# A change to a kernel

A Trainium2 kernel in raw Bass. Each change is traced through the code before it is run; then its result is given, and at the end why.

## The inputs

From the reference program:

~~~python
kernel_name = 'mk_recurrent_d2_jaxref_r8_dc5f8d'
~~~

The reference program's inputs, by name, type and shape:

~~~text
L0_attn_x: float32 [2, 1024, 128]
L0_attn_WQ: float32 [128, 128]
L0_attn_WK: float32 [128, 128]
L0_attn_WV: float32 [128, 128]
L0_attn_WO: float32 [128, 128]
L0_ffn_gate: float32 [128, 8]
L0_ffn_experts_w1: float32 [8, 128, 512]
L0_ffn_experts_w2: float32 [8, 512, 128]
L0_ffn_experts_w3: float32 [8, 128, 512]
L1_attn_W_omega: float32 [128, 128]
L1_attn_b_omega: float32 [128]
L1_attn_log_scale: float32 [128]
L1_attn_ln_gamma: float32 [512]
L1_attn_ln_beta: float32 [512]
L1_attn_W1: float32 [256, 512]
L1_attn_b1: float32 [256]
L1_attn_W2: float32 [128, 256]
L1_attn_b2: float32 [128]
L1_ffn_router_w: float32 [128, 8]
L1_ffn_w0_kernel: float32 [8, 128, 688]
L1_ffn_w1_kernel: float32 [8, 128, 688]
L1_ffn_wo_kernel: float32 [8, 688, 128]
~~~

## The kernel

This version passes the check below. Parts that the changes do not touch are left out, as marked.

~~~python
from contextlib import ExitStack
import numpy as np
import concourse.bass as bass
from concourse import mybir
ALU = mybir.AluOpType
ACT = mybir.ActivationFunctionType
F32 = mybir.dt.float32
BF16 = mybir.dt.bfloat16
I32 = mybir.dt.int32
I16 = mybir.dt.int16
AX_X = mybir.AxisListType.X
P = 128
B, S, D = 2, 1024, 128
T = B * S
NT = T // P
H, DK = 16, 8
HG = 4
NG = B * (H // HG)
QT = S // P
E = 8
I0 = 512
NB0 = 2 * T // P + E - 1
XB0, YB0 = 8, 4
XLOOPS = NB0 // XB0
assert NB0 % XB0 == XB0 - 1 and XB0 % YB0 == 0
KR = 9 * DK
# ... lines 27 to 29 left out
HT = 6
TW = 64
HS = [(125 * k, 125 if k < 4 else 124) for k in range(HT - 1)] + [(H1 - TW, TW)]
HD = [slice(0, hn) for _, hn in HS[:-1]] + [slice(0, P)]
HP = [slice(0, hn) for _, hn in HS[:-1]] + [slice(P - TW, P)]
ROW = D + 2
BIG = 3.0e38
EPS = 1e-5
W_META, ID_META = D, D + 1
SCALE = float(DK) ** -0.5
C_ID, C_UP, C_LT, C_SEL, C_K128, C_BLK, C_SLOT, C_DUMP = 0, 128, 256, 384, 392, 408, 448, 576
C_GRP = 608
C_W = 624
TWO_PI = 2.0 * float(np.pi)
# ... lines 44 to 46 left out
ROUND = 12582912.0
PI_DOWN = 3.1415925
HALF_PI = float(np.float32(np.pi / 2))
def heads_of(j, n):
    if n > 256:
        return (j,)
    if n > 128:
        return (j, j + 1) if j % 2 == 0 else ()
    return tuple(range(HG)) if j == 0 else ()
STAGES = [(half, kt) for half in range(2) for kt in range(QT // 2 * half + QT // 2)]
NS = len(STAGES)
def exp_steps(stage):
    half, kt = STAGES[stage]
    heads = [heads_of(j, 512 - max(0, P * kt - 512 * half)) for j in range(HG)]
    return [("exp", stage, h) for h in heads if h]
def max_steps(g, i):
    steps = []
    for j in range(HG):
        for half in range(2 if i >= QT // 2 else 1):
            heads = heads_of(j, min(512, (i + 1) * P - 512 * half))
            if heads:
                steps.append(("p1", g, heads, i, half))
    return steps
def exp_units(stages):
    return sum(len(exp_steps(r)) for r in range(stages))
EXP_UNITS = exp_units(NS)
TALL = 96
CHOICE_STEPS = 13
POSITION_STEPS = 22
SPREAD_BANK = (1, 3, 0, 2)
SCATTER_AT, SCATTER_EVERY = 3 * EXP_UNITS + 20, 3
EXPERTS_AT = (6, 3)
MIDDLE = {2: [("attn_turn", 0)], 4: [("attn_turn", 1)], 7: [("attn_out", 0)], 9: [("attn_out", 1)],
          16: [("combine", 0)], 19: [("combine", 1)], 21: [("gate", 0), ("gate", 1)], 25: [("finish", 0)], 26: [("finish", 1)],
          28: [("norm", 0)], 32: [("norm", 1)], 36: [("x_turn", 0)], 38: [("x_turn", 1)], 41: [("logits1",)]}
MAX_TILES = ((3, 0, 2, 1), (7, 4, 6, 5))
OPENING, LEAD, ROW_DELAY = 22, 40, 3
def maxima_stream():
    steps, due = [], []
    def count(step):
        steps.append(step)
        for d in due:
            d[0] -= 1
        while due and due[0][0] <= 0:
            steps.append(due.pop(0)[1])
# ... lines 92 to 101 left out
def routing_step(k, pair):
    turn, rest = divmod(EXP_UNITS * (k - 1) + pair, 2)
    if k < 1 or not rest:
        return []
    if turn < CHOICE_STEPS:
        return [("choice",)]
    if turn == CHOICE_STEPS + 1:
        return [("counts",)]
    return [("position",)] if CHOICE_STEPS + 2 <= turn < CHOICE_STEPS + 2 + POSITION_STEPS else []
# ... lines 111 to 113 left out
    def maxima(upto):
        part = []
        while place[0] < len(stream) and (place[1] < upto or stream[place[0]][0] not in ("p1", "pad")):
            step = stream[place[0]]
            place[0] += 1
            place[1] += step[0] in ("p1", "pad")
            if step[0] != "pad":
                part.append(step)
        return part
# ... lines 123 to 155 left out
def value_steps(k, r):
    if r % 2 == 0:
        return []
    if r == 1:
        return [("pv", k - 1, NS - 2), ("pv", k - 1, NS - 1), ("evac", k - 1, 1)] if k > 0 else []
    if k == NG:
        return []
    return [("pv", k, r - 3), ("pv", k, r - 2)] + ([("evac", k, 0)] if r - 2 == QT // 2 - 1 else [])
PLANS = all_plans()
def build(nc, x, WQ, WK, WV, WO, gate, w1, w2, w3, WomT, b_om, log_scale, gamma, beta, W1T, b1, W2T, b2,
          router, w0k, w1k, wok, consts, pos_rows, ids, pad_rows, spread_rows, out):
    x_t = x.rearrange("b (n p) d -> p (b n) d", p=P)
    out_t = out.rearrange("b (n p) d -> p (b n) d", p=P)
    qscr = nc.dram_tensor("q_parts", (P, 3, T), BF16, kind="Internal").ap()
    kscr = nc.dram_tensor("k_parts", (P, 3, 3, T), BF16, kind="Internal").ap()
    xs0 = nc.dram_tensor("slots0", (NB0 * P, ROW), F32, kind="Internal").ap()
    dest1 = nc.dram_tensor("dest1", (SLOTS1 + 2 * T, 1), I32, kind="Internal").ap()
    ys = [nc.dram_tensor("results0", (2 * T + NB0 * P, D), F32, kind="Internal").ap(),
          nc.dram_tensor("results1", (2 * T + SLOTS1, D), F32, kind="Internal").ap()]
    with ExitStack() as ctx:
        def sb(name, shape, dt=F32):
            return ctx.enter_context(nc.sbuf_tensor(name, shape, dt))
        def sem(name):
            return ctx.enter_context(nc.semaphore(name))
        C = sb("C", [P, C_W])
# ... lines 181 to 202 left out
        AW, MW = 101 * 256, 66 * 256
        arena = sb("arena", [P, AW + MW])
        def region(at, words, dt=F32):
            a = arena[:, at:at + words]
            return a if dt is F32 else a.bitcast(dt)
        QK = region(0, 12288, BF16).rearrange("p (s j o t) -> p s j o t", s=3, j=HG, o=2)
# ... lines 209 to 214 left out
        V = region(20480, NT * H * 9).rearrange("p (n h d) -> p n h d", n=NT, h=H)
        OT = region(22784, 1024)
        mrow = region(23808, 1024, BF16).rearrange("p (s t) -> p s t", s=2)
        MP = region(24832, 1024, BF16).rearrange("p (s m c) -> p s m c", s=2, m=32)
# ... lines 219 to 239 left out
        ya = region(A2, 2048).rearrange("p (n d) -> p n d", d=D)
        yb = region(A2 + 2048, 2048).rearrange("p (n d) -> p n d", d=D)
        x1 = region(A2 + 4096, 2048).rearrange("p (n d) -> p n d", d=D)
        s_sb = region(A2 + 6144, 2048).rearrange("p (n d) -> p n d", d=D)
# ... lines 244 to 249 left out
        W2T_sb = region(13440, 256).rearrange("p (c o) -> p c o", c=2)
# ... lines 251 to 268 left out
        h1g = region(8192, 4096).rearrange("p (o t) -> p o t", o=2)
        banks = ctx.enter_context(nc.psum_tensor("banks", [P, 8, 512], F32))
        psE = banks[:, 0:4, :].rearrange("p (s a) c -> p s (a c)", s=2)
        psM = banks[:, 4:6, :]
# ... lines 273 to 275 left out
        O = banks[:, 7, :]
        turned_in, mixed = banks[:, 4, 0:P], banks[:, 5, 0:D]
        names = """sum_ps sum_sb ld_const bc_done rows_in half_ready sqrt0_in sqrt0_out ld_spread stacked_done sel_ps sel_a sel_d ld_proj ld_moe0 ld_posr ld_L1 pads_in pads1_in xn_ready xT_ps xT_sb proj_ps
# ... lines 279 to 283 left out
            rb_sb h1_ps h1_pre h1_act h2_ps s1_done out_done dve_chain route_op gates_exp gates_d v_ones
            r_done p2_done mem_set zero_o x2_done wg_ps wg_done el_done sqrt_in sqrt_out
            y1_done disp_ps disp_sb oh_ready dest_in sin_done u1_ps g1_ps hid1_done act1_done gate_zero tail_zero xn1_ready aT0_sb xT0_sb"""
        Z = {n: sem(n) for n in names.split()}
# ... lines 288 to 299 left out
        def chain(eng, name):
            count = [0]
            def link(ins):
                count[0] += 1
                ins.then_inc(Z[name], 1)
                eng.wait_ge(Z[name], count[0])
            return link
        def over_tiles(a):
            return a.unsqueeze(1).to_broadcast([P, NT, E])
        def over_experts(a):
            return a.unsqueeze(2).to_broadcast([P, NT, E])
        @block.sync
        def _(sp):
# ... lines 313 to 322 left out
            for s in range(3):
                for rows_at, o, value in ((slice(KR, P), 0, 0), (slice(KR, TALL), 1, 0), (slice(TALL, P), 1, 2)):
                    sp.dma_start(fill[rows_at, s, :, o, :],
                                 bass.AP(spread_rows.tensor, (3 * HG * DK + value) * 2 * HG * KR,
# ... lines 327 to 330 left out
            def store_parts(b):
                cols = slice(b * S, (b + 1) * S)
                sp.wait_ge(Z["rem_done"], 4 * (b + 1))
                sp.dma_start(qscr[:, :, cols], parts_q[:, :, cols]).then_inc(qk_store[b], 16)
                for a in range(3):
                    sp.dma_start(kscr[:, a, :, cols], parts_k[:, :, cols]).then_inc(qk_store[b], 16)
            def load_group(g):
                b, hq = divmod(g, H // HG)
                slot = g % 3
                if g < 3 or g == H // HG:
                    sp.wait_ge(qk_store[b], 64)
                if g >= 3:
# ... lines 343 to 350 left out
            def load_block(c, j):
                sp.dma_start(xb0[:, c, :], xs0[bass.ds(j * P, P), :]).then_inc(xb_in[c], 16)
# ... lines 353 to 355 left out
            def first_blocks():
                sp.wait_ge(Z["scattered"], 16 * 2 * NT)
                for c in range(XB0):
                    load_block(c, c)
            def later_blocks():
                with sp.Fori(0, XLOOPS - 1) as i:
                    for c in range(XB0):
                        sp.wait_ge(Z["y_done"], XB0 * i + c + 1)
                        load_block(c, XB0 * i + c + XB0)
                for c in range(XB0 - 1):
                    sp.wait_ge(Z["y_done"], XB0 * (XLOOPS - 1) + c + 1)
                    load_block(c, XB0 * XLOOPS + c)
            def load_results():
                sp.wait_ge(Z["y_done"], NB0)
                for c in range(YB0):
                    sp.wait_ge(yb_out[c], 16 * ((NB0 - c + YB0 - 1) // YB0))
                for c in range(2):
                    tiles = slice(8 * c, 8 * c + 8)
                    sp.dma_start(ya[:, tiles, :], ys[0][c * S:(c + 1) * S, :].rearrange("(n p) d -> p n d", p=P)).then_inc(ld_y[c], 16)
                    sp.dma_start(yb[:, tiles, :], ys[0][T + c * S:T + (c + 1) * S, :].rearrange("(n p) d -> p n d", p=P)).then_inc(ld_y[c], 16)
                sp.dma_start(x1, x_t).then_inc(Z["ld_posr"], 16)
            for g in range(NG):
                if g == EXPERTS_AT[0] + 1:
# ... lines 379 to 409 left out
            sp.dma_start(vecs[:, 2:6], gamma.rearrange("(c p) -> p c", p=P), allow_slow_non_contiguous=True).then_inc(Z["ld_L1"], 16)
            sp.dma_start(vecs[:, 6:10], beta.rearrange("(c p) -> p c", p=P), allow_slow_non_contiguous=True).then_inc(Z["ld_L1"], 16)
            sp.dma_start(vecs[:, 10:12], b1.rearrange("(c p) -> p c", p=P), allow_slow_non_contiguous=True).then_inc(Z["ld_L1"], 16)
            sp.wait_ge(Z["f_done"], 2)
            sp.dma_start(pscale, bass.AP(pos_rows.tensor, 0, [[0, P], [1, S]])).then_inc(Z["ld_L1"], 16)
            sp.dma_start(rpos, bass.AP(pos_rows.tensor, S, [[0, P], [1, S]])).then_inc(Z["ld_L1"], 16)
            sp.dma_start(iota, bass.AP(pos_rows.tensor, 2 * S, [[0, P], [1, 512]])).then_inc(Z["ld_L1"], 16)
            sp.dma_start(W2T_sb, W2T.rearrange("(c p) o -> p c o", p=P)).then_inc(Z["ld_L1"], 16)
            sp.dma_start(b2_sb, bass.AP(b2.tensor, 0, [[0, P], [1, D]])).then_inc(Z["ld_L1"], 16)
            def load_expert(e):
                s = e % 2
                if e >= 2:
                    sp.wait_ge(Z["g1_ps"], HT * (e - 1))
                sp.dma_start(ew[s][0], w0k[e, :, :]).then_inc(w_in[s], 16)
                sp.dma_start(ew[s][1][:, TW:H1], w1k[e, :, 0:H1 - TW]).then_inc(w_in[s], 16)
                sp.dma_start(ew[s][1][:, 0:TW], w1k[e, :, H1 - TW:H1]).then_inc(w_in[s], 16)
                if e >= 2:
                    sp.wait_ge(Z["ew_free"], e - 1)
                sp.dma_start(ew[s][2][0:125, 0:4, :],
                             wok[e, 0:500, :].rearrange("(k p) m -> p k m", p=125)).then_inc(wo_in[s], 16)
                sp.dma_start(ew[s][2][0:124, 4, :], wok[e, 500:H1 - TW, :]).then_inc(wo_in[s], 16)
                sp.dma_start(ew[s][2][P - TW:P, 5, :], wok[e, H1 - TW:H1, :]).then_inc(wo_in[s], 16)
            for e in range(E):
                load_expert(e)
                if e == 3:
                    sp.wait_ge(Z["scattered"], 16 * 4 * NT)
                    sp.dma_start(dest, dest1[0:SLOTS1, :].rearrange("(p j) o -> p (j o)", p=P)).then_inc(Z["dest_in"], 16)
            for s in range(4):
                sp.wait_ge(y1_out[s], 64 * (E // 4))
            for c in range(2):
                tiles = slice(8 * c, 8 * c + 8)
                sp.dma_start(ya[:, tiles, :], ys[1][c * S:(c + 1) * S, :].rearrange("(n p) d -> p n d", p=P)).then_inc(ld_y1[c], 16)
                sp.dma_start(yb[:, tiles, :], ys[1][T + c * S:T + (c + 1) * S, :].rearrange("(n p) d -> p n d", p=P)).then_inc(ld_y1[c], 16)
            for c in range(4):
                sp.wait_ge(Z["x2_done"], c + 1)
                sp.dma_start(out_t[:, 4 * c:4 * c + 4, :], x1[:, 4 * c:4 * c + 4, :]).then_inc(Z["out_done"], 16)
            sp.wait_ge(Z["out_done"], 64)
        @block.gpsimd
        def _(pool):
            pool.memset(V, 1.0).then_inc(Z["v_ones"], 1)
            pool.memset(mpart[:, :, :], -BIG).then_inc(Z["mem_set"], 1)
            pool.memset(MP, 0.0).then_inc(Z["mem_set"], 1)
            def scatter_rows():
                for a in range(2):
                    for n in range(NT):
                        pool.wait_ge(Z["e_ready"], SCATTER_AT + SCATTER_EVERY * (NT * a + n))
                        pool.indirect_dma_start(xs0, bass.IndirectOffsetOnAxis(ap=posn[:, a, n:n + 1], axis=0),
                                                rows[a][:, n, :], None).then_inc(Z["scattered"], 16)
            def scatter_destinations():
                for a in range(2):
                    pool.wait_ge(Z["routed"], 2 + a)
                    for n in range(NT):
                        if NT * a + n >= 4:
                            pool.wait_ge(Z["hid1_done"], (2 * (NT * a + n) - 4) // 3)
                        pool.indirect_dma_start(dest1, bass.IndirectOffsetOnAxis(ap=posn[:, a, n:n + 1], axis=0),
                                                idt[:, NT * a + n:NT * a + n + 1], None).then_inc(Z["scattered"], 16)
            pool.wait_ge(Z["pads_in"], 16)
            pool.wait_ge(Z["routed"], 1)
            pool.wait_ge(Z["rows_ready"], 1)
            scatter_rows()
            def scatter_results(c, j):
                pool.wait_ge(Z["y_done"], j + 1)
                pool.nop(nofuse=True)
                pool.indirect_dma_start(ys[0], bass.IndirectOffsetOnAxis(ap=yb0[:, c, ID_META:ROW].bitcast(I32), axis=0),
                                        yb0[:, c, 0:D], None).then_inc(yb_out[c], 16)
            with pool.Fori(0, NB0 // YB0) as i:
                for c in range(YB0):
                    scatter_results(c, YB0 * i + c)
            for j in range(NB0 // YB0 * YB0, NB0):
                scatter_results(j % YB0, j)
            pool.wait_ge(Z["pads1_in"], 32)
            pool.wait_ge(Z["pv_done"], NG * NS)
            for s in range(2):
                pool.memset(ew[s][2][0:P - TW, 5, :], 0.0)
            pool.wait_ge(Z["disp_ps"], G1)
            for s in range(2):
                ins = pool.memset(hT1[0:P - TW, s, 5, :], 0.0)
            ins.then_inc(Z["tail_zero"], 1)
            scatter_destinations()
            pool.wait_ge(Z["dest_in"], 16)
            for e in range(E):
                pool.wait_ge(Z["y1_done"], e + 1)
                for m in range(4):
                    pool.indirect_dma_start(
                        ys[1], bass.IndirectOffsetOnAxis(ap=dest[:, 4 * e + m:4 * e + m + 1], axis=0),
                        yb1[:, e % 4, m, :], None).then_inc(y1_out[e % 4], 16)
        @block.scalar
        def _(act):
            def sqrt_of(times):
                tiles = (slice(0, QT), slice(QT, NT), slice(0, NT))[times - 1]
                act.wait_ge(Z["sqrt_in"], times)
                act.activation(rstd[:, 1, tiles], rstd[:, 0, tiles], ACT.Sqrt).then_inc(Z["sqrt_out"], 1)
# ... lines 502 to 505 left out
            def spread_out(copy, u):
                w, half, j = u // 2 % 2, u % 2, u // 4
                act.wait_ge(Z["sel_ps"], u + 1)
                return copy(QK[0:KR, 0, j, w, 512 * half:512 * half + 512], banks[0:KR, SPREAD_BANK[u % 4], :])
            def across_copy(c):
                act.wait_ge(Z["xT_ps"], c + 1)
                act.copy(xnT[:, 512 * c:512 * c + 512], psM[:, 0, :]).then_inc(Z["xT_sb"], 1)
            across_copy(0)
            for c in range(4):
                cols = slice(512 * c, 512 * c + 512)
                for v in (2 * c, 2 * c + 1):
                    part = (parts_q, parts_k)[v % 2]
# ... lines 518 to 526 left out
                act.copy(V[:, 4 * c:4 * c + 4, :, 0:DK],
                         psM[:, 1, :].rearrange("p (n h d) -> p n h d", n=4, h=H)).then_inc(Z["v_sb"], 1)
            for u in range(0, 4 * HG, 2):
                spread_out(act.copy, u).then_inc(Z["sel_a"], 1)
# ... lines 531 to 538 left out
            def x_copy(c, j):
                act.wait_ge(Z["a_ps"], j + 1)
                if not isinstance(j, int) or j >= 2:
                    act.wait_ge(Z["u_ps"], j - 1)
                act.copy(xT0[:, c % 2, :], turned_in).then_inc(Z["a_sb"], 1)
            def silu(c, j):
                act.wait_ge(Z["g_ps"], j + 1)
                if not isinstance(j, int) or j >= 2:
                    act.wait_ge(Z["hid_done"], j - 1)
                act.activation(sg0[:, c % 2, :], psE[:, c % 2, 0:512], ACT.Silu).then_inc(Z["sg_done"], 1)
            w3_of = [act.alloc_register(f"w3_of{c}") for c in range(2)]
            def gather_w3(c, j):
                if not isinstance(j, int) or j >= 2:
                    act.wait_ge(Z["u_ps"], j - 1)
                act.reg_load(w3_of[c % 2], blk_e[0:1, bass.ds(j, 1)])
                e = act.snap(w3_of[c % 2], min_val=0, max_val=E - 1)
                act.copy(w_now[:, c % 2, 1, :], w3_sb[:, bass.ds(e * 512, 512)]).then_inc(Z["w3_now"], 1)
# ... lines 556 to 570 left out
            def gate_half(times, c):
                act.wait_ge(Z["f_done"], 2 * times + c + 1)
                act.activation(ya[:, 8 * c:8 * c + 8, :], ya[:, 8 * c:8 * c + 8, :], ACT.Silu).then_inc(Z["gated"], 1)
            act.wait_ge(qk_store[0], 64)
            act.wait_ge(qk_store[1], 64)
# ... lines 576 to 604 left out
            for c in range(2, 4):
                act.wait_ge(Z["aT_ps"], c - 1)
                act.copy(attnT[:, 512 * c:512 * c + 512], psM[:, c % 2, :]).then_inc(Z["aT_sb"], 1)
            for c in range(2, 4):
                act.wait_ge(Z["s_ps"], c - 1)
                act.copy(s_sb[:, 4 * c:4 * c + 4, :], psM[:, c % 2, :].rearrange("p (n d) -> p n d", d=D)).then_inc(Z["s_done"], 1)
            act.wait_ge(Z["ld_L1"], 16 * 12)
            act.activation(vecs[:, 12:13], vecs[:, 1:2], ACT.Exp).then_inc(Z["el_done"], 1)
            sqrt_of(2)
            for c in range(2, 4):
                act.wait_ge(Z["xT_ps"], 3 + c)
                act.copy(xnT[:, 512 * c:512 * c + 512], psM[:, c % 2, :]).then_inc(Z["xT_sb"], 1)
            act.wait_ge(Z["gates_d"], 2)
            act.activation(rt[:, 1, :, :], rt[:, 1, :, :], ACT.Exp).then_inc(Z["gates_exp"], 1)
            for g in range(G1):
                act.wait_ge(Z["disp_ps"], g + 1)
                act.copy(XT1[:, :, g, :], psM[:, g % 2, :].rearrange("p (e c) -> p e c", e=E)).then_inc(Z["disp_sb"], 1)
            def gelu1(e, k):
                act.wait_ge(Z["g1_ps"], HT * e + k + 1)
                if not isinstance(e, int) or HT * e + k >= 2:
                    act.wait_ge(Z["hid1_done"], HT * e + k - 1)
                act.activation(act1[HP[k], k % 2, :], psE[0:HS[k][1], k % 2, 0:512],
                               ACT.Gelu_apprx_tanh).then_inc(Z["act1_done"], 1)
# ... lines 628 to 663 left out
        def _(dve):
            link = chain(dve, "dve_chain")
            def norm_moments(b):
                for n in range(QT * b, QT * b + QT):
                    ins = dve.bn_stats(stat[:, n, :], x1[:, n, :])
                link(ins)
                for n in range(QT * b, QT * b + QT):
                    ins = dve.bn_aggr(mv[:, n, :], stat[:, n, :])
                link(ins)
                tiles = slice(QT * b, QT * b + QT)
                dve.tensor_scalar(rstd[:, 0, tiles], mv[:, tiles, 1], EPS, None, ALU.add).then_inc(Z["sqrt_in"], 1)
            def norm_rows(b):
                dve.wait_ge(Z["sqrt_out"], b + 1)
                refine(slice(QT * b, QT * b + QT))
                dve.wait_ge(Z["scattered"], 32 * NT)
                dve.wait_ge(Z["rows_ready"], 1)
                for n in range(QT * b, QT * b + QT):
                    ins = dve.tensor_scalar(xn[:, n, :], x1[:, n, :], mv[:, n, 0:1], rstd[:, 2, n:n + 1],
                                            ALU.subtract, ALU.mult)
                ins.then_inc(Z["xn1_ready"], 1)
            def root(var, times):
                dve.tensor_scalar(rstd[:, 0, :], var, EPS, None, ALU.add).then_inc(Z["sqrt_in"], 1)
                dve.wait_ge(Z["sqrt_out"], times)
                refine(slice(0, NT))
            def refine(tiles):
                var, sq, inv, t = (rstd[:, i, tiles] for i in range(4))
                link(dve.reciprocal(inv, sq))
                link(dve.tensor_tensor(t, inv, inv, ALU.mult))
                link(dve.tensor_tensor(t, t, var, ALU.mult))
                link(dve.tensor_scalar(t, t, -0.5, 1.5, ALU.mult, ALU.add))
                link(dve.tensor_tensor(inv, inv, t, ALU.mult))
            def first_max(values, best, onehot, t1, t2):
                link(dve.tensor_reduce(best, values, AX_X, ALU.max))
                link(dve.tensor_tensor(t1, values, over_experts(best), ALU.is_equal))
                link(dve.tensor_tensor(t1, t1, over_tiles(C[:, C_SEL:C_SEL + E]), ALU.mult))
                link(dve.tensor_reduce(t2, t1, AX_X, ALU.max))
                link(dve.tensor_tensor(onehot, t1, over_experts(t2), ALU.is_equal))
            def picked(dst, onehot, values, t):
                link(dve.tensor_tensor(t, onehot, values, ALU.mult))
                link(dve.tensor_reduce(dst, t, AX_X, ALU.add))
            R = [rt[:, i, :, :] for i in range(11)]
# ... lines 705 to 710 left out
            def moments(b):
                tiles = slice(QT * b, QT * b + QT)
                dve.wait_ge(ld_x[b], 16)
                for n in range(QT * b, QT * b + QT):
                    ins = dve.bn_stats(stat[:, n, :], x_in[:, n, :])
                link(ins)
                for n in range(QT * b, QT * b + QT):
                    ins = dve.bn_aggr(mv[:, n, :], stat[:, n, :])
                link(ins)
                dve.tensor_scalar(rstd[:, 0, tiles], mv[:, tiles, 1], EPS, None, ALU.add).then_inc(Z["sqrt0_in"], 1)
            def normalised(b):
                tiles = slice(QT * b, QT * b + QT)
                dve.wait_ge(Z["sqrt0_out"], b + 1)
                refine(tiles)
                for n in range(QT * b, QT * b + QT):
                    ins = dve.tensor_scalar(xn[:, n, :], x_in[:, n, :], mv[:, n, 0:1], rstd[:, 2, n:n + 1],
                                            ALU.subtract, ALU.mult)
                return ins
# ... lines 729 to 767 left out
            def begin(ins):
                begun[0] += 1
                ins.then_inc(Z["route_op"], 1)
            def after():
                dve.wait_ge(Z["route_op"], begun[0])
            def first_max_steps(values, best, onehot, t1, t2):
                yield begin(dve.tensor_reduce(best, values, AX_X, ALU.max))
                after()
                yield begin(dve.tensor_tensor(t1, values, over_experts(best), ALU.is_equal))
                after()
                yield begin(dve.tensor_tensor(t1, t1, over_tiles(C[:, C_SEL:C_SEL + E]), ALU.mult))
                after()
                yield begin(dve.tensor_reduce(t2, t1, AX_X, ALU.max))
                after()
                yield begin(dve.tensor_tensor(onehot, t1, over_experts(t2), ALU.is_equal))
                after()
            def picked_steps(dst, onehot, t):
                yield begin(dve.tensor_tensor(t, onehot, R[5], ALU.mult))
                after()
                yield begin(dve.tensor_reduce(dst, t, AX_X, ALU.add))
                after()
            def choice0():
                yield from first_max_steps(R[0], r_[0], R[2], R[4], r_[4])
                yield begin(dve.scalar_tensor_tensor(R[1], R[2], -BIG, R[0], ALU.mult, ALU.add))
                after()
                yield from first_max_steps(R[1], r_[1], R[3], R[4], r_[4])
                yield dve.tensor_tensor(sel_b[:, 0, :, :], R[2], R[3], ALU.add).then_inc(Z["selb_ready"], 1)
                yield dve.tensor_tensor(r_[2], r_[1], r_[0], ALU.subtract).then_inc(Z["gates_d"], 1)
# ... lines 796 to 841 left out
            def hidden(c, j):
                dve.wait_ge(Z["sg_done"], j + 1)
                dve.wait_ge(Z["u_ps"], j + 1)
                if not isinstance(j, int) or j >= 2:
                    dve.wait_ge(Z["y_ps"], j - 1)
                dve.tensor_tensor(hT0[:, c % 2, :], psE[:, c % 2, 512:1024], sg0[:, c % 2, :],
                                  ALU.mult).then_inc(Z["hid_done"], 1)
            def result(c, j, uses):
                dve.wait_ge(Z["y_ps"], j + 1)
                if not isinstance(uses, int) or uses:
                    dve.wait_ge(yb_out[c % YB0], 16 * uses)
                xb, yb = xb0[:, c % XB0, :], yb0[:, c % YB0, :]
                dve.tensor_scalar(yb[:, 0:D], mixed, xb[:, W_META:ID_META], None, ALU.mult)
                dve.tensor_copy(yb[:, ID_META:ROW].bitcast(I32), xb[:, ID_META:ROW].bitcast(I32)).then_inc(Z["y_done"], 1)
            w1_of = [dve.alloc_register(f"w1_of{c}") for c in range(2)]
            def gather_w1(c, j):
                if not isinstance(j, int) or j >= 2:
                    dve.wait_ge(Z["u_ps"], j - 1)
                dve.reg_load(w1_of[c % 2], blk_e[0:1, bass.ds(j, 1)])
                e = dve.snap(w1_of[c % 2], min_val=0, max_val=E - 1)
                dve.tensor_copy(w_now[:, c % 2, 0, :], w1_sb[:, bass.ds(e * 512, 512)]).then_inc(Z["w1_now"], 1)
# ... lines 863 to 884 left out
            def combine(sem_, value, c):
                tiles = slice(8 * c, 8 * c + 8)
                dve.wait_ge(sem_, value)
                dve.tensor_tensor(ya[:, tiles, :], ya[:, tiles, :], yb[:, tiles, :], ALU.add).then_inc(Z["f_done"], 1)
            def finish(layer, c):
                tiles = slice(4 * c, 4 * c + 4)
                dve.wait_ge(Z["gated"], 2 * layer + c // 2 + 1)
                link(dve.tensor_tensor(ya[:, tiles, :], ya[:, tiles, :], s_sb[:, tiles, :], ALU.mult))
                return dve.tensor_tensor(x1[:, tiles, :], x1[:, tiles, :], ya[:, tiles, :], ALU.add)
# ... lines 894 to 896 left out
            def unit_ready():
                dve.wait_ge(Z["m_ready"], unit + 1)
                return ring_m[unit % 4]
            for k in range(-1, NG + 1):
                for step in PLANS[k]:
# ... lines 902 to 974 left out
                    elif step[0] == "attn_out":
                        c = step[1]
                        dve.tensor_copy(s_sb[:, 4 * c:4 * c + 4, :], unit_ready().rearrange("p (n d) -> p n d", d=D)).then_inc(Z["m_free"], 1)
                        unit += 1
                    elif step[0] == "finish":
# ... lines 980 to 1031 left out
            def pair(a):
                return a.rearrange("p (g i) e -> p g i e", i=2)
# ... lines 1034 to 1070 left out
            def summed_half(c, t, b):
                cols = slice(S * b, S * b + S)
                link(dve.tensor_tensor_scan(t[:, cols], ones_f[:, 0:1].to_broadcast([P, S]), ctxT[:, c, cols], 0.0, ALU.mult, ALU.add))
            def averaged(t):
                tv = t.rearrange("p (b t) -> p b t", b=B)
                link(dve.tensor_tensor(tv, tv, rpos.unsqueeze(1).to_broadcast([P, B, S]), ALU.mult))
            def phase_half(b):
                cols = slice(S * b, S * b + S)
                dve.wait_ge(Z["om_done"], 4)
                link(dve.tensor_tensor_scan(tmpB[:, cols], ones_f[:, 0:1].to_broadcast([P, S]), tmpA[:, cols], 0.0, ALU.mult, ALU.add))
            def phase_less(w):
                link(dve.scalar_tensor_tensor(tmpB, tmpA, -w, tmpB, ALU.mult, ALU.add))
            def first_layer_centred():
                dve.wait_ge(Z["wg_ps"], 1)
                for c in range(4):
                    ins = dve.tensor_tensor(W1g[:, c, :], W1g[:, c, :], psO[:, 512:768], ALU.subtract)
                ins.then_inc(Z["wg_done"], 1)
            def recurrence(e, k):
# ... lines 1089 to 1131 left out
                elif (e, k) == (6, 1):
                    link(dve.tensor_tensor(s_sb, xn, b2_sb.unsqueeze(1).to_broadcast([P, NT, D]), ALU.add))
            def context_norm():
                dve.wait_ge(Z["st_ps"], 1)
                for a in range(2):
                    ins = dve.tensor_copy(r_[a].rearrange("p (c n) -> p c n", c=4),
                                          psO[:, 512 * a:512 * a + 512].rearrange("p (n c r) -> p c n r", n=4, c=4)[:, :, :, 0])
                link(ins)
                link(dve.tensor_tensor(r_[2], r_[0], r_[0], ALU.mult))
                link(dve.tensor_tensor(r_[3], r_[1], r_[2], ALU.subtract))
                root(r_[3], 3)
                for n in range(NT):
                    ins = dve.tensor_scalar(sinT[:, P * n:P * n + P], ident, rstd[:, 2, n:n + 1], None, ALU.mult)
                ins.then_inc(Z["rb_diag"], 1)
            def hidden1(s, e, k):
                dve.wait_ge(Z["act1_done"], HT * e + k + 1)
                if k < HT - 1:
                    dve.wait_ge(Z["u1_ps"], (HT - 1) * e + k + 1)
                if not isinstance(e, int) or e >= 2:
                    dve.wait_ge(Z["ew_free"], e - 1)
                at = 0 if k == HT - 1 else 512
                dve.tensor_tensor(hT1[HP[k], s, k, :], psE[HP[k], k % 2, at:at + 512], act1[HP[k], k % 2, :],
                                  ALU.mult).then_inc(Z["hid1_done"], 1)
            def result1(e):
                dve.wait_ge(Z["ew_free"], e + 1)
                if e >= 4:
                    dve.wait_ge(y1_out[e % 4], 64 * (e // 4))
                dve.tensor_copy(yb1[:, e % 4, :, :], psM[:, e % 2, :].rearrange("p (m d) -> p m d", m=4)).then_inc(Z["y1_done"], 1)
            for e in range(E):
                for k in range(HT):
                    hidden1(e % 2, e, k)
                    recurrence(e, k)
                    if k == 1 and e:
                        result1(e - 1)
            result1(E - 1)
            context_norm()
            def scaled(u):
                c, o = divmod(u, 2)
                cols = slice(512 * c, 512 * c + 512)
                dve.wait_ge(Z["h1_ps"], u + 1)
                dve.wait_ge(Z["rb_sb"], c + 1)
                dve.tensor_tensor(h1g[:, o, cols], psE[:, u % 2, 0:512], cosT[:, cols], ALU.mult).then_inc(Z["h1_pre"], 1)
            def attended(c):
                dve.wait_ge(Z["h2_ps"], c + 1)
                tiles = slice(4 * c, 4 * c + 4)
                dve.tensor_tensor(s_sb[:, tiles, :], psM[:, c % 2, :].rearrange("p (n d) -> p n d", d=D),
                                  s_sb[:, tiles, :], ALU.add).then_inc(Z["s1_done"], 1)
                dve.wait_ge(Z["s1_done"], c + 1)
            def weighted(c):
                tiles = slice(8 * c, 8 * c + 8)
                dve.wait_ge(ld_y1[c], 32)
                for a, y in enumerate((ya, yb)):
                    ins = dve.tensor_tensor(y[:, tiles, :], y[:, tiles, :],
                                            rows[a][:, tiles, W_META:ID_META].to_broadcast([P, 8, D]), ALU.mult)
                link(ins)
                combine(ld_y1[c], 32, c)
            for c in range(4):
                scaled(2 * c)
                scaled(2 * c + 1)
                if c:
                    attended(c - 1)
                if c == 2:
                    weighted(0)
                    weighted(1)
            for c in range(3):
                finish(1, c).then_inc(Z["x2_done"], 1)
            attended(3)
            finish(1, 3).then_inc(Z["x2_done"], 1)
        @block.tensor
        def _(pe):
            def across(n, dst):
                return pe.transpose(dst, xn[:, n, :], ident)
            pe.wait_ge(Z["ld_const"], 32)
            pe.wait_ge(Z["ld_proj"], 64)
            pe.wait_ge(Z["half_ready"], 1)
            def across_chunk(c):
                if c == 2:
                    pe.wait_ge(Z["xn_ready"], 1)
                for n in range(4):
                    ins = across(4 * c + n, psM[:, 0, P * n:P * n + P])
                ins.then_inc(Z["xT_ps"], 1)
            across_chunk(0)
            for c in range(4):
                cols = slice(512 * c, 512 * c + 512)
                pe.wait_ge(Z["xT_sb"], c + 1)
                for v in (2 * c, 2 * c + 1):
                    if v >= 2:
                        pe.wait_ge(Z["r_done"], v - 1)
                    pe.matmul(psE[:, v % 2, 0:512], wqkv[:, v % 2, :], xnT[:, cols], start=True, stop=True).then_inc(Z["proj_ps"], 1)
                if c < 3:
                    across_chunk(c + 1)
                if c:
                    pe.wait_ge(Z["v_sb"], c)
                for n in range(4):
                    ins = pe.matmul(psM[:, 1, P * n:P * n + P], xnT[:, 512 * c + P * n:512 * c + P * n + P], wqkv[:, 2, :],
                                    start=True, stop=True)
                ins.then_inc(Z["v_ps"], 1)
            def counts(l, n, ps):
                pe.wait_ge(Z["selb_ready"], l + 1)
                chosen = sel_b[:, 0:n // 128, :, :].rearrange("p a n e -> p (a n e)")
                pe.matmul(ps[:, 0:n], before_b, chosen, start=True, stop=True)
                pe.matmul(ps[:, 256:256 + n], ones_b, chosen, start=True, stop=True).then_inc(Z["pre_ps"], 1)
# ... lines 1234 to 1249 left out
            def turn_in(c, j, uses):
                pe.wait_ge(xb_in[c % XB0], 16 * uses)
                if not isinstance(j, int) or j >= 1:
                    pe.wait_ge(Z["a_sb"], j)
                pe.transpose(turned_in, xb0[:, c % XB0, 0:D], ident).then_inc(Z["a_ps"], 1)
            expert = [pe.alloc_register(f"expert{c}") for c in range(4)]
            def read_expert(c, j):
                pe.reg_load(expert[c % 4], blk_e[0:1, bass.ds(j, 1)])
            def up(c, j, last=False):
                pe.wait_ge(Z["a_sb"], j + 1)
                for w, (gathered, drained, done) in enumerate((("w1_now", "sg_done", "g_ps"), ("w3_now", "hid_done", "u_ps"))):
                    pe.wait_ge(Z[gathered], j + 1)
                    if not isinstance(j, int) or j >= 2:
                        pe.wait_ge(Z[drained], j - 1)
                    for k in range(4):
                        ins = pe.matmul(psE[:, c % 2, 512 * w + P * k:512 * w + P * k + P], w_now[:, c % 2, w, P * k:P * k + P],
                                        xT0[:, c % 2, :], start=True, stop=True)
                    ins.then_inc(Z[done], 1)
                if not last:
                    read_expert(c + 1, j + 1)
            def down(c, j):
                e = pe.snap(expert[c % 4], min_val=0, max_val=E - 1)
                pe.wait_ge(Z["hid_done"], j + 1)
                if not isinstance(j, int) or j >= 1:
                    pe.wait_ge(Z["y_done"], j)
                for k in range(4):
                    ins = pe.matmul(mixed, hT0[:, c % 2, P * k:P * k + P],
                                    w2_sb[:, bass.ds(e * 512 + k * P, P)], start=(k == 0), stop=(k == 3))
                ins.then_inc(Z["y_ps"], 1)
# ... lines 1279 to 1302 left out
            def unit_free():
                if unit >= 4:
                    pe.wait_ge(Z["m_free"], unit - 3)
                return ring_m[unit % 4]
            pe.wait_ge(Z["rows_in"], 16 * 9)
            for k in range(-1, NG + 1):
                for step in PLANS[k]:
                    if step[0] == "exp":
# ... lines 1311 to 1313 left out
                        n = 512 * half + 512 - q
                        if kt == 0 and heads[0] == 0:
                            pe.wait_ge(mrow_in[half], 64 * (k + 1))
                        if e >= 3:
                            pe.wait_ge(Z["e_free"], e - 2)
                        for at, j in enumerate(heads):
                            ins = pe.matmul(ring_e[e % 3][:, at * n:at * n + n], QK[:, slot, j, 1, P * kt:P * kt + P],
                                            QK[:, slot, j, 0, q:q + n], start=True, stop=kt // 4 != half)
# ... lines 1322 to 1325 left out
                    elif step[0] == "p1":
# ... lines 1327 to 1333 left out
                        ps = unit_free()
                        for at, j in enumerate(heads):
                            ins = pe.matmul(ps[:, at * n:at * n + n], QK[0:TALL, slot, j, 0, P * i:P * i + P],
                                            QK[0:TALL, slot, j, 1, 512 * half:512 * half + n], start=True, stop=len(heads) == 1)
# ... lines 1338 to 1425 left out
            for c in range(2, 4):
                for n in range(4):
                    ins = pe.transpose(psM[:, c % 2, P * n:P * n + P], attn[:, 4 * c + n, :], ident)
                ins.then_inc(Z["aT_ps"], 1)
            for c in range(2, 4):
                pe.wait_ge(Z["aT_sb"], 2)
                for n in range(4):
                    q = P * (4 * c + n)
                    ins = pe.matmul(psM[:, c % 2, P * n:P * n + P], attnT[:, q:q + P], wo_sb, start=True, stop=True)
                ins.then_inc(Z["s_ps"], 1)
            pe.wait_ge(Z["ld_L1"], 16 * 12)
# ... lines 1437 to 1442 left out
            for c in range(2, 4):
                for n in range(4):
                    ins = across(4 * c + n, psM[:, c % 2, P * n:P * n + P])
                ins.then_inc(Z["xT_ps"], 1)
            pe.wait_ge(Z["xT_sb"], 6)
            for n in range(QT, NT):
                ins = pe.matmul(psE[:, 0, E * (n - QT):E * (n - QT) + E], xnT[:, P * n:P * n + P], gate_sb[:, 1, 0:E], start=True, stop=True)
            ins.then_inc(Z["lg_ps"], 1)
            counts(1, 256, psM[:, 1, :])
            pe.wait_ge(Z["ld_L1"], 16 * 12)
            for c in range(4):
# ... lines 1454 to 1460 left out
            for g in range(G1):
# ... lines 1462 to 1464 left out
                for i in range(2):
                    ins = pe.matmul(psM[:, g % 2, :], xn[:, 2 * g + i, :], oh[:, (2 * g + i) % 8, :], start=(i == 0), stop=(i == 1))
                ins.then_inc(Z["disp_ps"], 1)
            pe.wait_ge(Z["om_done"], 4)
            def up1(s, e, k, uses):
                h0, hn = HS[k]
                if k == 0:
                    pe.wait_ge(w_in[s], 48 * uses)
                if e == 0 and k == 0:
                    pe.wait_ge(Z["disp_sb"], G1)
                if not isinstance(e, int) or HT * e + k >= 2:
                    pe.wait_ge(Z["act1_done"], HT * e + k - 1)
                if k == 1 and e:
                    pe.wait_ge(Z["hid1_done"], HT * e)
                if k == HT - 1:
                    pe.matmul(psE[:, k % 2, 0:512], up_tail[s], XT1[:, e, :, :], start=True, stop=True).then_inc(Z["g1_ps"], 1)
                    return
                pe.matmul(psE[0:hn, k % 2, 0:512], ew[s][0][:, h0:h0 + hn], XT1[:, e, :, :], start=True, stop=True).then_inc(Z["g1_ps"], 1)
                if not isinstance(e, int) or HT * e + k >= 2:
                    pe.wait_ge(Z["hid1_done"], HT * e + k - 1)
                pe.matmul(psE[0:hn, k % 2, 512:1024], ew[s][1][:, TW + h0:TW + h0 + hn], XT1[:, e, :, :], start=True, stop=True).then_inc(Z["u1_ps"], 1)
            def down1(s, e):
                pe.wait_ge(wo_in[s], 48 * (e // 2 + 1))
                pe.wait_ge(Z["hid1_done"], HT * (e + 1))
                if e >= 2:
                    pe.wait_ge(Z["y1_done"], e - 1)
                if e == 0:
                    pe.wait_ge(Z["tail_zero"], 1)
                for m in range(4):
                    for k in range(HT):
                        ins = pe.matmul(psM[:, e % 2, P * m:P * m + P], hT1[HD[k], s, k, P * m:P * m + P], ew[s][2][HD[k], k, :],
                                        start=(k == 0), stop=(k == HT - 1))
                ins.then_inc(Z["ew_free"], 1)
            def moments(a, src):
                pe.wait_ge(*((Z["ctx_ready"], 2) if a == 0 else (Z["sq_done"], 4)))
                for f in range(4):
                    for c in range(4):
                        ins = pe.matmul(psO[32 * c:32 * c + 32, 512 * a:512 * a + 512], ones_d[:, 0:32], src[f][:, 512 * c:512 * c + 512],
                                        start=(f == 0), stop=(f == 3))
                ins.then_inc(Z["sum_ps"], 1)
            for e in range(E):
                for k in range(HT):
                    up1(e % 2, e, k, e // 2 + 1)
                    if k == 1 and e:
                        down1((e - 1) % 2, e - 1)
                if e == E - 2:
                    pe.wait_ge(Z["wg_done"], 1)
                    moments(0, [ctxT[:, c, :] for c in range(4)])
            moments(1, [tmpA, tmpB, cosT, sinT])
            down1(1, E - 1)
            for a in range(2):
                pe.wait_ge(Z["sum_sb"], a + 1)
                for n in range(4):
                    ins = pe.transpose(psO[:, 512 * a + P * n:512 * a + P * n + P], sums[:, a, P * n:P * n + P], ident)
            ins.then_inc(Z["st_ps"], 1)
            def spread_scales():
                pe.wait_ge(Z["rb_diag"], 1)
                for c in range(4):
                    if c >= 2:
                        pe.wait_ge(Z["rb_sb"], c - 1)
                    pe.matmul(psO[:, 512 * (c % 2):512 * (c % 2) + 512], ones_f[:, :], sinT[:, 512 * c:512 * c + 512],
                              start=True, stop=True).then_inc(Z["rb_ps"], 1)
            def layer_1(u):
                c, o = divmod(u, 2)
                if u >= 2:
                    pe.wait_ge(Z["h1_pre"], u - 1)
                for f in range(4):
                    ins = pe.matmul(psE[:, u % 2, 0:512], W1g[:, f, P * o:P * o + P], ctxT[:, f, 512 * c:512 * c + 512],
                                    start=(f == 0), stop=(f == 3))
                ins.then_inc(Z["h1_ps"], 1)
            def layer_2(c):
                pe.wait_ge(Z["h1_act"], 2 * c + 2)
                if c >= 2:
                    pe.wait_ge(Z["s1_done"], c - 1)
                for n in range(4):
                    q = P * (4 * c + n)
                    for o in range(2):
                        ins = pe.matmul(psM[:, c % 2, P * n:P * n + P], h1g[:, o, q:q + P], W2T_sb[:, o, :], start=(o == 0), stop=(o == 1))
                ins.then_inc(Z["h2_ps"], 1)
            for c in range(4):
                layer_1(2 * c)
                layer_1(2 * c + 1)
                if c == 0:
                    spread_scales()
                    pe.wait_ge(Z["y1_done"], E)
                if c:
                    layer_2(c - 1)
            layer_2(3)
_INS = ["L0_attn_x", "L0_attn_WQ", "L0_attn_WK", "L0_attn_WV", "L0_attn_WO", "L0_ffn_gate", "L0_ffn_experts_w1",
        "L0_ffn_experts_w2", "L0_ffn_experts_w3", "L1_attn_W_omega", "L1_attn_b_omega", "L1_attn_log_scale",
        "L1_attn_ln_gamma", "L1_attn_ln_beta", "L1_attn_W1", "L1_attn_b1", "L1_attn_W2", "L1_attn_b2",
        "L1_ffn_router_w", "L1_ffn_w0_kernel", "L1_ffn_w1_kernel", "L1_ffn_wo_kernel"]
_TURNED = {"L1_attn_W_omega", "L1_attn_W1", "L1_attn_W2"}
def shape_constants():
    p = np.arange(P)
    n = np.arange(NT)
    c = np.zeros((P, C_W), np.float32)
    c[:, C_ID:C_ID + P] = np.eye(P)
    c[:, C_UP:C_UP + P] = np.where(p[None, :] > p[:, None], -BIG, 0.0)
    c[:, C_LT:C_LT + P] = p[:, None] < p[None, :]
    c[:, C_SEL:C_SEL + E] = E - np.arange(E)
    c[:, C_K128:C_K128 + 16] = P * np.arange(16)
    c[:, C_BLK:C_BLK + NB0] = np.arange(NB0)
    slot = np.arange(E)[None, :] * C1 + 1 + 0 * n[:, None]
    c[:, C_SLOT:C_SLOT + NT * E] = slot.reshape(-1)[None, :]
    for a in range(2):
        c[:, C_DUMP + NT * a:C_DUMP + NT * (a + 1)] = SLOTS1 + a * T + n[None, :] * P + p[:, None]
    g = n * G1 // NT
    c[:, C_GRP:C_GRP + NT] = (g % 2) * 2048 + g // 2 - 1.0 / 16.0
    t = np.arange(1, S + 1, dtype=np.float64)
    pos = np.stack([1.0 / np.sqrt(t), 1.0 / t, t]).astype(np.float32)
    ids = np.concatenate([n[None, :] * P + p[:, None], T + n[None, :] * P + p[:, None],
# ... lines 1577 to 1588 left out
def kernel(**inputs):
# ... lines 1590 to 1595 left out
    def give(name, a):
        a = _np.ascontiguousarray(a)
        arrays[f"in_{name}_dram"] = a
        args[name] = nc.dram_tensor(f"in_{name}_dram", a.shape, _mybir.dt.from_np(a.dtype), kind="ExternalInput").ap()
# ... lines 1600 to 1604 left out
    out = nc.dram_tensor("out_0_dram", (B, S, D), _mybir.dt.float32, kind="ExternalOutput").ap()
# ... lines 1606 to 1611 left out
~~~

## The check

Each version is built for the chip and then run in the instruction-level simulator with its race detector on. The run must end, and the outputs must be finite and agree with the reference within bounds. A version can fail by a data race, a semaphore race, a deadlock, NaN or inf, wrong values, a read of memory that it has not written, or a refusal by the build. The simulator fills memory that was never written with NaN and refuses most reads of bytes that still belong to an earlier tile.

## Change 1, to the kernel above

~~~diff
--- before.py
+++ after.py
@@ -440,10 +440,10 @@
                 tiles = slice(8 * c, 8 * c + 8)
                 sp.dma_start(ya[:, tiles, :], ys[1][c * S:(c + 1) * S, :].rearrange("(n p) d -> p n d", p=P)).then_inc(ld_y1[c], 16)
                 sp.dma_start(yb[:, tiles, :], ys[1][T + c * S:T + (c + 1) * S, :].rearrange("(n p) d -> p n d", p=P)).then_inc(ld_y1[c], 16)
-            for c in range(4):
-                sp.wait_ge(Z["x2_done"], c + 1)
-                sp.dma_start(out_t[:, 4 * c:4 * c + 4, :], x1[:, 4 * c:4 * c + 4, :]).then_inc(Z["out_done"], 16)
-            sp.wait_ge(Z["out_done"], 64)
+            for i, (t0, t1) in enumerate(((0, 4), (4, 8), (8, 12), (12, 14), (14, 16))):
+                sp.wait_ge(Z["x2_done"], i + 1)
+                sp.dma_start(out_t[:, t0:t1, :], x1[:, t0:t1, :]).then_inc(Z["out_done"], 16)
+            sp.wait_ge(Z["out_done"], 16 * 5)
         @block.gpsimd
         def _(pool):
             pool.memset(V, 1.0).then_inc(Z["v_ones"], 1)
@@ -1185,18 +1185,29 @@
                                             rows[a][:, tiles, W_META:ID_META].to_broadcast([P, 8, D]), ALU.mult)
                 link(ins)
                 combine(ld_y1[c], 32, c)
-            for c in range(4):
-                scaled(2 * c)
-                scaled(2 * c + 1)
-                if c:
-                    attended(c - 1)
-                if c == 2:
-                    weighted(0)
-                    weighted(1)
-            for c in range(3):
+            def last_half(i):
+                tiles = slice(12 + 2 * i, 14 + 2 * i)
+                dve.wait_ge(Z["h2_ps"], 4 + i)
+                link(dve.tensor_tensor(s_sb[:, tiles, :], psM[:, 1 - i, 256 * i:256 * i + 256].rearrange("p (n d) -> p n d", d=D),
+                                       s_sb[:, tiles, :], ALU.add))
+                link(dve.tensor_tensor(ya[:, tiles, :], ya[:, tiles, :], s_sb[:, tiles, :], ALU.mult))
+                dve.tensor_tensor(x1[:, tiles, :], x1[:, tiles, :], ya[:, tiles, :], ALU.add).then_inc(Z["x2_done"], 1)
+            for u in range(4):
+                scaled(u)
+            weighted(0)
+            attended(0)
+            scaled(4)
+            weighted(1)
+            scaled(5)
+            attended(1)
+            scaled(6)
+            for c in range(2):
                 finish(1, c).then_inc(Z["x2_done"], 1)
-            attended(3)
-            finish(1, 3).then_inc(Z["x2_done"], 1)
+            scaled(7)
+            attended(2)
+            finish(1, 2).then_inc(Z["x2_done"], 1)
+            for i in range(2):
+                last_half(i)
         @block.tensor
         def _(pe):
             def across(n, dst):
@@ -1539,8 +1550,11 @@
                 for n in range(4):
                     q = P * (4 * c + n)
                     for o in range(2):
-                        ins = pe.matmul(psM[:, c % 2, P * n:P * n + P], h1g[:, o, q:q + P], W2T_sb[:, o, :], start=(o == 0), stop=(o == 1))
-                ins.then_inc(Z["h2_ps"], 1)
+                        ins = pe.matmul(psM[:, (c + (c == 3 and n >= 2)) % 2, P * n:P * n + P], h1g[:, o, q:q + P], W2T_sb[:, o, :], start=(o == 0), stop=(o == 1))
+                    if n == 3 or (c, n) == (3, 1):
+                        ins.then_inc(Z["h2_ps"], 1)
+                    if (c, n) == (3, 1):
+                        pe.wait_ge(Z["s1_done"], 3)
             for c in range(4):
                 layer_1(2 * c)
                 layer_1(2 * c + 1)
~~~

### Trace

1. Diff inventory.
- SP: the four stores of `x1` tiles become five, with tile ranges 0-4, 4-8, 8-12, 12-14, 14-16. They touch `x2_done`, `out_done`, `x1` and `out_t`.
- DVE: new `last_half(i)` touches `h2_ps`, `dve_chain`, `x2_done`, `psM`, `s_sb`, `ya` and `x1`.
- DVE: the tail order becomes scaled 0-3, weighted 0, attended 0, scaled 4, weighted 1, scaled 5, attended 1, scaled 6, finish 0 and 1, scaled 7, attended 2, finish 2, last_half 0 and 1.
- PE: `layer_2(3)` sends n=2,3 to the other `psM` bank, increments `h2_ps` twice, and waits for `s1_done` 3 between the halves.

2. SP counts. `sp.wait_ge(Z["x2_done"], i + 1)` asks for 1, 2, 3, 4, 5. The increments in DVE order are finish(1,0), finish(1,1), finish(1,2), last_half(0), last_half(1). These write tiles 0-3, 4-7, 8-11, 12-13 and 14-15. Each store matches the increment that it waits for, because DVE is a strict FIFO. Five stores give 80 on `out_done`, and the final wait is `16 * 5`. The last wait needs the full total, so stores finishing out of order cannot meet it early. The output is covered once.

3. Bank arithmetic in `layer_2`. The index is `(c + (c == 3 and n >= 2)) % 2`. For c=0,1,2 the term is False, so the banks are 0, 1, 0. For c=3, n=0,1 give bank 1 and n=2,3 give (3+1)%2 = 0. Columns are `P * n`: 0-255 in bank 1, then 256-511 in bank 0. `last_half(0)` reads `psM[:, 1, 0:256]`, and `last_half(1)` reads `psM[:, 0, 256:512]`. Both reshape to 2 tiles of 128 and match 12-13 and 14-15. The producer and the consumer agree.

4. `h2_ps` counts. The increment is now inside the n loop under `n == 3 or (c, n) == (3, 1)`. For c=0,1,2 it fires once, giving 1, 2, 3. For c=3 it fires after n=1 (4) and n=3 (5). `ins` is the o=1 matmul each time, so the increment sits on the last matmul of its part; the Trainium skill's tensor-engine page states that matmuls start and complete in program order. `attended(c)` waits c+1 for c=0..2, and `last_half(i)` waits 4+i. All are exact.

5. Does PE overwrite bank 1 before it is drained? `layer_2(3)` waits `s1_done` 2, which attended(1) raises after reading bank 1. Does it overwrite bank 0 before attended(2) has read it? After (3,1) comes `pe.wait_ge(Z["s1_done"], 3)`, and the third increment is on attended(2)'s add. So n=2 starts after that read. The matmul at n=2 has `start=(o == 0)`, which clears bits over bank 0 only. Its two-matmul group closes before the next one begins, so no open sum is lost.

6. Bank conflict. While attended(2) reads bank 0, PE may write n=0,1 in bank 1. While last_half(0) reads bank 1, PE writes bank 0. last_half(1) reads bank 0 after count 5, when PE has finished. The Trainium skill's PSUM page makes bank × quadrant the unit of collision, and these pairs are always in different banks. Closed by the wait for `s1_done` 3.

7. Can the new PE wait form a cycle? attended(2) waits `h2_ps` 3 from layer_2(2), which precedes layer_2(3). On DVE it stands after scaled(7), finish(0) and finish(1). scaled(7) needs layer_1(7), also issued earlier by PE. Nothing between here and attended(2) needs `h2_ps` 4. No PE-DVE cycle arises from this wait.

8. PE-DVE progress in the earlier part.
- First trips: scaled(0) needs `h1_ps` 1 and `rb_sb` 1. PE issues layer_1(0), layer_1(1) and spread_scales before that matters. layer_1(2) and (3) need `h1_pre` 1 and 2, which scaled(0), (1) give.
- Middle: attended(0) needs layer_2(0), which needs `h1_act` 2, after layer_1(3). scaled(4) needs layer_1(4), waiting on `h1_pre` 3. scaled(5) needs layer_1(5), waiting on `h1_pre` 4. attended(1) needs `h1_act` 4. scaled(3) precedes all of these.
- Last: layer_1(6), (7) want `h1_pre` 5 and 6, given by scaled(4), (5). layer_2(2) wants `h1_act` 6 and `s1_done` 1; scaled(5) and attended(0) are already passed.
The order of `scaled` is still 0 to 7, so the `h1_pre` numbering holds.

9. `weighted(0)` now precedes attended(0). It waits `ld_y1[0]` 32, both half-loads. Those wait for `y1_out`, raised by Pool after `y1_done` 8, which DVE reached before `context_norm()`. No later DVE work is needed. It touches only `ya`, `yb` and reads `rows`. The DMA already wrote those bytes on its own schedule, so moving the multiply exposes no new lifetime. `link(ins)` on the second multiply orders both before `combine`, by DVE FIFO. `f_done` becomes 3 then 4, the values `gate_half(1, 0)` and `gate_half(1, 1)` use.

10. `finish(1,0)` and `finish(1,1)` wait for `gated` 3 and now stand before scaled(7). Does the scalar engine reach its first late gate without `h1_pre` 8? If its queue put all eight `h1_act` steps before `gate_half(1, 0)`, it would wait on scaled(7), which sits behind finish: a cycle. The loop that issues these is in lines 628 to 663, left out. What is printed shows only the gate's own condition, `f_done` 3, satisfied earlier than before. The order remains unseen, a risk but not a finding.

11. Data of finish(0), (1): `s_sb` tiles 0-7 come from attended(0), (1), each followed by `dve.wait_ge(Z["s1_done"], c + 1)`. The `ya` product is linked before the add to `x1`. finish(1,2) comes after attended(2) and waits `gated` 4.

12. `last_half` has no `gated` wait of its own. Who orders its `ya[12:16]` against the scalar Silu on tiles 8-15? finish(1,2) waits `gated` 2+1+1 = 4 on the same queue beforehand, closing it. Its two intermediate results, `s_sb` and `ya`, are each linked before their reader. The first add has one PSUM input and one SBUF input, within the one-PSUM-input rule, writes fp32 SBUF, and all operands start at partition 0.

13. Dropped increment: attended(3) no longer raises `s1_done` to 4. Printed waits on it are at most 3: layer_2 uses 1, 2, 3 and attended uses 1, 2, 3. No printed waiter is stranded.

14. Weighing. The riskiest new PSUM access is the n=2,3 write into bank 0, closed by `pe.wait_ge(Z["s1_done"], 3)`. Counts, halves and tile ranges agree. The only remaining hazard is a deadlock through the unseen scalar order between the late gate and the last `h1_act` steps. No printed line establishes it, so the forecast is a pass with that reservation.

Verdict before the run: it passes the check (chance of passing: 77 in 100).

### Result

The version passed the check. It also gave the right result on a Trainium2 chip.

## Why change 1 passed

A near version failed with a data race:

~~~text
PsumBankConflict: PSUM bank conflict (core 0): DVE READ(banks) and the earlier PE WRITE(banks) both use PSUM bank 5, partitions 0-31, and nothing orders them: the earlier instruction is PE instruction #2923 and engine DVE is only synchronized with PE instructions through #2919.
Prior Instruction I-8785 :  PE Matmult out=[dt.float32@banks_set+2944:[[4096, 128], [1, 128]]] in=[dt.float32@arena_set+13568:[[42752, 128], [1, 128]], dt.float32@arena_set+12160:[[42752, 128], [1, 128]]] start_tensor_calc=False stop_tensor_calc=True tile_size=(128, 128) tile_position=(0, 0)  update:S[h2_ps]++1
[cut]
~~~

From that version to this one:

~~~diff
--- before.py
+++ after.py
@@ -1189,5 +1189,5 @@
                 tiles = slice(12 + 2 * i, 14 + 2 * i)
                 dve.wait_ge(Z["h2_ps"], 4 + i)
-                link(dve.tensor_tensor(s_sb[:, tiles, :], psM[:, 1, 256 * i:256 * i + 256].rearrange("p (n d) -> p n d", d=D),
+                link(dve.tensor_tensor(s_sb[:, tiles, :], psM[:, 1 - i, 256 * i:256 * i + 256].rearrange("p (n d) -> p n d", d=D),
                                        s_sb[:, tiles, :], ALU.add))
                 link(dve.tensor_tensor(ya[:, tiles, :], ya[:, tiles, :], s_sb[:, tiles, :], ALU.mult))
@@ -1551,7 +1551,9 @@
                     q = P * (4 * c + n)
                     for o in range(2):
-                        ins = pe.matmul(psM[:, c % 2, P * n:P * n + P], h1g[:, o, q:q + P], W2T_sb[:, o, :], start=(o == 0), stop=(o == 1))
+                        ins = pe.matmul(psM[:, (c + (c == 3 and n >= 2)) % 2, P * n:P * n + P], h1g[:, o, q:q + P], W2T_sb[:, o, :], start=(o == 0), stop=(o == 1))
                     if n == 3 or (c, n) == (3, 1):
                         ins.then_inc(Z["h2_ps"], 1)
+                    if (c, n) == (3, 1):
+                        pe.wait_ge(Z["s1_done"], 3)
             for c in range(4):
                 layer_1(2 * c)
~~~

The fragile place is the split of `layer_2(3)`. After the fourth `h2_ps` increment, `last_half(0)` reads its half while PE still has n=2,3 to write. `(c + (c == 3 and n >= 2)) % 2` sends those writes to `psM` bank 0, and `last_half` reads `psM[:, 1 - i, ...]`, so the read in bank 1 never meets them. Bank 0 was last read by `attended(2)`, and `pe.wait_ge(Z["s1_done"], 3)` holds PE until that read is done.

The near version kept all four n in bank 1 and read `psM[:, 1, ...]`. The message names bank 5, which is `psM` index 1. The output offset 2944 is 5*512 + 384, so n=3, and the instruction updates `h2_ps`. DVE is ordered only through #2919. Four matmuls later, #2923 ends n=3, so #2919 fits the end of n=1 and the reader is very likely `last_half(0)`, though the message does not name it. The column ranges were disjoint.

The deciding rule is in the message and on the Trainium skill's PSUM page: accesses by two engines are guarded by bank and quadrant, not by address. That page reports collisions on disjoint columns too. The near version on a chip: not run. The near version lacked the added `s1_done` wait too; the new banks without that wait: not run.

The trace in hindsight. The forecast was right. Steps 3, 5 and 6 decided it: bank 1 for n=0,1, bank 0 for n=2,3, and the wait for `s1_done` 3 before bank 0 is rewritten. The numbers recount correctly: `h2_ps` reaches 5, `x2_done` 5, `out_done` 80, and `gated` 4 is waited for before `last_half`. Step 10 left the scalar order open because those lines are left out; the pass settles that it causes no deadlock in the simulator, and the correct chip run agrees.

To carry over. When a PSUM result is split so that one engine drains the first part while PE writes the rest, check that the parts lie in different banks or quadrants, and that PE waits for the last reader of the bank or quadrant it moves into.
